# A change to a kernel

A Trainium2 kernel in raw Bass for eight cores. Each change is traced through the code before it is run; then its result is given, and at the end why.

## The inputs

The reference program's inputs, by name, type and shape, before any split over the cores:

~~~text
L0_attn_x: float32 [2, 4096, 4096]
L0_attn_Wq: float32 [4096, 4096]
L0_attn_Wk: float32 [128, 4096]
L0_attn_Wv: float32 [128, 4096]
L0_attn_Wo: float32 [4096, 4096]
L0_ffn_base_W: float32 [4096, 4096]
L0_ffn_router_W: float32 [8, 4096]
L0_ffn_lora_A: float32 [8, 4096, 16]
L0_ffn_lora_B: float32 [8, 16, 4096]
~~~

## The kernel

This version passes the check below. Parts that the changes do not touch are left out, as marked.

~~~python
import contextlib
import numpy as np
import concourse.bass as bass
import concourse.mybir as mybir
from concourse.bass_utils import run_bass_kernel_spmd
F32 = mybir.dt.float32
BF16 = mybir.dt.bfloat16
AF = mybir.ActivationFunctionType
ALU = mybir.AluOpType
D = 4096
DH = 128
H = 32
TOWN = 1024
TEXT = 1536
NT = 8
NTX = 12
OC = 512
NSLAB = D // OC
EPS = 1e-5
SCALE = 1.0 / float(np.sqrt(DH))
NCORES = 8
XO = [2, 3, 4, 5, 6, 7, 8, 9, 0, 1, 10, 11]
NQF = 4
UNITS = ([(h, 0) for h in range(NQF)] + [(h, 1) for h in range(NQF)]
         + [(h, f) for h in range(NQF, H) for f in range(2)])
UNIT_AT = {u: n for n, u in enumerate(UNITS)}
NSTEP = 64
GAPS = [5, 5, 3, 5, 4, 2, 4, 3]
LAST_FILL = -(-(len(UNITS) - 2 * NQF) * 32 // sum(GAPS))
GAPS_END = [2, 2, 1, 1, 1, 1, 1, 1]
D_EARLY = 30
BK = [6, 7, 0, 1, 2, 3, 4, 5]
def _rope_cache(S=4096, Dh=DH, base=10000.0):
    inv_freq = 1.0 / base ** (np.arange(0, Dh, 2, dtype=np.float32) / Dh)
    t = np.arange(S, dtype=np.float32)
    f = np.outer(t, inv_freq)
    cos = np.zeros((S, Dh), dtype=np.float32)
    sin = np.zeros((S, Dh), dtype=np.float32)
    cos[:, 0::2] = np.cos(f); cos[:, 1::2] = np.cos(f)
    sin[:, 0::2] = np.sin(f); sin[:, 1::2] = np.sin(f)
    return cos, sin
def _rope_places():
    out = [([], [], []) for _ in range(NSTEP)]
    done, u = 0, 2 * NQF
    for i in range(LAST_FILL):
        for k, n in enumerate(GAPS):
            done += n
            while u < len(UNITS) and done >= 32 * (u - 2 * NQF + 1):
                out[i][0 if k < 2 else 1 if k < 7 else 2].append(u)
                u += 1
    assert u == len(UNITS)
    return out
def build_program():
    nc = bass.Bass("TRN2", target_bir_lowering=False)
    def din(name, shape, dt=F32):
        return nc.dram_tensor(name, list(shape), dt, kind="ExternalInput").ap()
# ... lines 57 to 60 left out
    wo_p = din("wo_p", (32 * 128, D))
    base_p = din("base_p", (32 * 128, D))
    ra_p = din("ra_p", (128, 32 * 136))
    b_all = din("b_all", (128, D))
    cos_o = din("cos_o", (128, TOWN))
    sin_o = din("sin_o", (128, TOWN))
# ... lines 67 to 70 left out
    identity = din("identity", (128, 128))
    out_hbm = nc.dram_tensor("out", [TOWN, D], F32, kind="ExternalOutput").ap()
    x1_dram = nc.dram_tensor("x1_scratch", [TOWN, D], BF16, kind="Internal").ap()
    R1 = 16384 + 64
    R2 = R1 + 65536
    W0 = R2 + 65536
    X0 = W0 + 4 * 8192
    CONST = X0 + 47168
    def sb(name, shape, dt, off):
        return nc.alloc_sbuf_tensor_at(name, list(shape), dt, offset=off)
    ln1T = sb("ln1T", (128, 32, TOWN), BF16, R1)
    y = sb("y", (128, NT, D), BF16, R1)
    xst = [sb(f"xst{i}", (128, D), F32, R2 + 16384 * i) for i in range(2)]
    xt = [sb(f"xt{i}", (128, D), BF16, R2 + 32768 + 8192 * i) for i in range(2)]
    lnh = [sb(f"lnh{i}", (128, 32, 128), BF16, R2 + 49152 + 8192 * i) for i in range(2)]
    attn_T = sb("attn_T", (128, 32, TOWN), BF16, R2)
    ln2T = sb("ln2T", (128, 32, TOWN), BF16, R2)
    woff = [W0 + 8192 * i for i in range(4)] + [X0, X0 + 8192]
    wq_s = [sb(f"wq{i}", (128, 32, 128), BF16, woff[i]) for i in range(4)]
    wp_s = [sb(f"wp{i}", (128, 8, OC), BF16, woff[i]) for i in range(6)]
    wk_s = sb("wk_s", (128, 32, 128), BF16, X0)
    wv_s = sb("wv_s", (128, 32, 128), BF16, X0 + 8192)
    sig = [sb(f"sig{i}", (128, 6, 512), BF16, X0 + 6144 * i) for i in range(2)]
    bl = [sb(f"bl{i}", (128, 2, 2, 128), BF16, X0 + 12288 + 1024 * i) for i in range(2)]
    at1 = [sb(f"at1_{i}", (128, 128), F32, X0 + 14336 + 512 * i) for i in range(2)]
    at2 = [sb(f"at2_{i}", (128, 128), F32, X0 + 15360 + 512 * i) for i in range(2)]
    q_s = [sb(f"q{i}", (128, 2, TOWN), BF16, X0 + 16384 + 4096 * i) for i in range(3)]
    cosh_s = sb("cosh_s", (128, 512), F32, X0 + 16384 + 8192)
    sinh_s = sb("sinh_s", (128, 512), F32, X0 + 16384 + 10240)
    kT = sb("kT", (128, TEXT), BF16, X0 + 28672)
    v1 = sb("v1", (128, NTX, 130), BF16, X0 + 31744)
    coso_s = sb("coso_s", (128, TOWN), F32, X0 + 34880)
    sino_s = sb("sino_s", (128, TOWN), F32, X0 + 38976)
    rt1 = sb("rt1", (128, 512), F32, X0 + 43072)
    rt2 = sb("rt2", (128, 512), F32, X0 + 45120)
    ra_s = sb("ra_s", (128, 32, 136), BF16, X0 + 16384)
    xre = [sb(f"xre{i}", (128, D), BF16, X0 + 25088 + 8192 * i) for i in range(2)]
    brd = [sb(f"brd{i}", (128, OC), BF16, X0 + 41472 + 1024 * i) for i in range(2)]
    midgT = sb("midgT", (128, NT, 128), BF16, X0 + 43520)
    midg = [sb(f"midg{i}", (128, 128), BF16, X0 + 45568 + 256 * i) for i in range(2)]
    bny_a = sb("bny_a", (128, 4, 8, 6), F32, X0 + 46080)
    OST = [X0 + 4096 * i for i in range(4)] + [X0 + 16384, X0 + 20480]
    ost = [sb(f"ost{i}", (128, 1024), F32, OST[i]) for i in range(6)]
    identB = sb("identB", (128, 128), BF16, CONST)
    kbias_s = sb("kbias_s", (128, 24), F32, CONST + 256)
    alpha_s = sb("alpha_s", (128, 4, 2, 2), F32, CONST + 352)
    eps_s = sb("eps_s", (128, 1), F32, CONST + 416)
    bnf = [sb(f"bnf{i}", (128, 8, 6), F32, CONST + 448 + 192 * i) for i in range(2)]
    bny_b = sb("bny_b", (128, 4, 8, 6), F32, CONST + 832)
    small = sb("small", (128, 78), F32, CONST + 1600)
    mv = [small[:, 2 * i:2 * i + 2] for i in range(4)]
    lnv = [small[:, 8 + i:9 + i] for i in range(4)]
    rstd = [small[:, 12 + i:13 + i] for i in range(4)]
    nmr = [small[:, 16 + i:17 + i] for i in range(4)]
    rc4 = small[:, 20:24].rearrange("p (a b) -> p a b", a=2)
    u4 = [small[:, 24 + 4 * i:28 + 4 * i].rearrange("p (a b) -> p a b", a=2) for i in range(2)]
    u12 = [small[:, 32 + 2 * i:34 + 2 * i] for i in range(2)]
    m8 = small[:, 36:44]
    dlg = small[:, 44:52]
    edl = small[:, 52:60]
    gate = small[:, 60:68]
# ... lines 132 to 135 left out
    ps_all = es.enter_context(nc.psum_tensor("ps_all", [128, 4096], F32))
    ps = [ps_all[:, 512 * i:512 * (i + 1)] for i in range(8)]
    psb = [p.bitcast(BF16) for p in ps]
    def bny(t):
        return bny_a[:, t, :, :] if t < 4 else bny_b[:, t - 4, :, :]
    sem = lambda name: nc.alloc_semaphore(name=name)
    s_ident = sem("s_ident")
    s_cst = sem("s_cst")
    s_rope = sem("s_rope")
    s_one = sem("s_one")
    s_x = [[sem(f"s_x{b}{p}") for p in range(2)] for b in range(2)]
    s_wkv = sem("s_wkv")
    s_w = [sem(f"s_w{i}") for i in range(6)]
    s_ra = sem("s_ra")
    s_brd = [sem("s_brd0"), sem("s_brd1")]
    s_xre = [sem("s_xre0"), sem("s_xre1")]
    s_x1w = [sem("s_x1w0"), sem("s_x1w1")]
    s_x1r = [sem("s_x1r0"), sem("s_x1r1")]
    s_out = [sem(f"s_out{i}") for i in range(6)]
    s_ch = sem("s_ch")
    s_var = sem("s_var")
    s_lnl = sem("s_lnl")
    s_rs = sem("s_rs")
    s_nm = sem("s_nm")
    s_apv = sem("s_apv")
    s_aps = sem("s_aps")
    s_t1 = sem("s_t1")
    s_t1e = sem("s_t1e")
    s_kv = sem("s_kv")
    s_kfree = sem("s_kfree")
    s_kr = sem("s_kr")
# ... lines 167 to 177 left out
    s_pev = sem("s_pev")
    s_wf = sem("s_wf")
    s_v1 = sem("s_v1")
    s_r1 = sem("s_r1")
    s_n1 = sem("s_n1")
# ... lines 183 to 185 left out
    s_r2 = sem("s_r2")
    s_ap2 = sem("s_ap2")
    s_t2 = sem("s_t2")
    s_t2e = sem("s_t2e")
    s_rt = sem("s_rt")
    s_dl = sem("s_dl")
    s_ex = sem("s_ex")
    s_mg = sem("s_mg")
    s_mt = sem("s_mt")
    s_mte = sem("s_mte")
    s_ymm = sem("s_ymm")
    s_yev = sem("s_yev")
    s_vf = sem("s_vf")
    s_rf = sem("s_rf")
    s_nf = sem("s_nf")
    s_apf = sem("s_apf")
    s_fadd = sem("s_fadd")
    def x_at(k):
        return 16 * (k // 2 + 1)
    def w_head(h):
        return 16 * (h // 4 + 1)
    def w_piece(p):
        return 16 * ((8 if p % 6 < 4 else 0) + p // 6 + 1)
    def last_unit(h):
        return UNIT_AT[(h, 1)]
    def ln_of(d, k):
        if k < 8:
            return ln1T[:, d, k * 128:(k + 1) * 128]
        return lnh[k & 1][:, d, :]
    def sync_body(e):
        def x_tile(k):
            if k >= 2:
                e.wait_ge(s_apv, k - 1)
                e.wait_ge(s_aps, k - 1)
            for p in range(2):
                e.dma_start(out=xst[k & 1][:, 2048 * p:2048 * (p + 1)],
                            in_=x_ext[XO[k] * 128:(XO[k] + 1) * 128, 2048 * p:2048 * (p + 1)]
                            ).then_inc(s_x[k & 1][p], 16)
# ... lines 224 to 235 left out
            e.wait_ge(s_add, t + 1)
            e.dma_start(out=x1_dram[t * 128:(t + 1) * 128, :], in_=y[:, t, :]).then_inc(s_x1w[t & 1], 16)
        for t in range(2):
            if t == 0:
                e.wait_ge(s_x1w[0], 64)
                e.wait_ge(s_x1w[1], 64)
            e.dma_start(out=xre[t][:, :], in_=x1_dram[t * 128:(t + 1) * 128, :]).then_inc(s_x1r[t], 16)
        for t in range(NT):
            for p in range(4):
                n = 4 * t + p
                e.wait_ge(s_fadd, n + 1)
                e.dma_start(out=out_hbm[t * 128:(t + 1) * 128, 1024 * p:1024 * (p + 1)],
                            in_=ost[n % 6][:, :]).then_inc(s_out[n % 6], 16)
            if t + 2 < NT:
                e.dma_start(out=xre[t & 1][:, :], in_=x1_dram[(t + 2) * 128:(t + 3) * 128, :]
                            ).then_inc(s_x1r[t & 1], 16)
        for i in range(6):
            e.wait_ge(s_out[i], 16 * ((32 - i + 5) // 6))
        e.nop()
    def gpsimd_body(e):
        def head(h):
            e.dma_start(out=wq_s[h % 4].rearrange("p a b -> p (a b)"),
                        in_=wq_p[h * 128:(h + 1) * 128, :]).then_inc(s_w[h % 4], 16)
        def piece(p):
            src = wo_p if p < 32 else base_p
            r = (p % 32) * 128
            if p >= 6:
                s, k = (p - 6) // 4, (p - 6) % 4
                if k < 3:
                    e.wait_ge(s_wf, 3 * s + k + 1)
                elif s < 8:
                    e.wait_ge(s_pmm, 8 * (s + 1))
                else:
                    e.wait_ge(s_ymm, 8 * (s - 7))
            e.dma_start(out=wp_s[p % 6].rearrange("p a b -> p (a b)"),
                        in_=src[r:r + 128, :]).then_inc(s_w[p % 6], 16)
        def rider(s):
            if s >= 2:
                e.wait_ge(s_ymm, 8 * (s - 1))
            e.dma_start(out=brd[s & 1][:, :], in_=b_all[:, s * OC:(s + 1) * OC]).then_inc(s_brd[s & 1], 16)
        def residual(t):
            if t >= 2:
                e.wait_ge(s_add, t - 1)
            e.dma_start(out=xre[t & 1][:, :], in_=x_ext[(t + 2) * 128:(t + 3) * 128, :]
                        ).then_inc(s_xre[t & 1], 16)
        e.dma_start(out=identB[:, :], in_=identity[:, :]).then_inc(s_ident, 16)
        e.wait_ge(s_x[0][1], x_at(0))
        e.dma_start(out=wk_s.rearrange("p a b -> p (a b)"), in_=wk_p[:, :]).then_inc(s_wkv, 16)
        e.dma_start(out=wv_s.rearrange("p a b -> p (a b)"), in_=wv_p[:, :]).then_inc(s_wkv, 16)
        for h in range(NQF):
            e.wait_ge(s_x[h & 1][1], x_at(h + 2))
            head(h)
        for h in range(4, H):
            e.wait_ge(s_q, last_unit(h - 4) + 1)
            head(h)
        for p in range(4):
            e.wait_ge(s_q, last_unit(28 + p) + 1)
            piece(p)
        e.wait_ge(s_at, NSTEP)
        piece(4)
        piece(5)
        e.dma_start(out=ra_s.rearrange("p a b -> p (a b)"), in_=ra_p[:, :]).then_inc(s_ra, 16)
        rider(0)
        rider(1)
        residual(0)
        residual(1)
        for p in range(6, 34):
            piece(p)
        for t in range(2, 5):
            residual(t)
        for p in range(34, 38):
            piece(p)
        for t in range(5, NT):
            residual(t)
        for p in range(38, 64):
            piece(p)
            s = (p - 38) // 4 + 2
            if (p - 38) % 4 == 3 and s < NSLAB:
                rider(s)
    def tensor_body(e):
        def q_units(units):
            for h, f in units:
                u = UNIT_AT[(h, f)]
                bank = ps[6 + (u & 1)]
                if u >= 2:
                    e.wait_ge(s_qf, u - 1)
                if f == 0:
                    e.wait_ge(s_w[h % 4], w_head(h))
                if u in (0, NQF):
                    e.wait_ge(s_t1e, 16 * (f + 1))
                for d in range(32):
                    m = e.matmul(bank[:, :], wq_s[h % 4][:, d, :], ln1T[:, d, 512 * f:512 * (f + 1)],
                                 start=(d == 0), stop=(d == 31))
                    if d == 31:
                        m.then_inc(s_q)
                    yield
        def fill(gen, n):
            for _ in range(n):
                next(gen, None)
# ... lines 335 to 376 left out
        def scores(i, j):
            hp, c = i // 4, i % 4
            n = 6 * i + j
            if j == 0 and c == 0:
                e.wait_ge(s_qr, last_unit(2 * hp + 1) + 1)
            if n >= 3:
                e.wait_ge(s_sig, n - 2)
            e.matmul(ps[n % 3].rearrange("p (h q) -> p h q", h=2),
                     kT[:, 256 * c + 128 * j:256 * c + 128 * j + 128],
                     q_s[hp % 3][:, :, 256 * c:256 * c + 256], start=True, stop=True).then_inc(s_sc)
        def av(i, h):
            c = i % 4
# ... lines 389 to 401 left out
        def at_transposes(i):
            e.wait_ge(s_bl, 4 * (i + 1))
            if i >= 1:
                e.wait_ge(s_ate, i)
            for h in range(2):
                for qh in range(2):
                    n = 2 * h + qh
                    m = e.transpose(psb[5][:, n * 128:(n + 1) * 128], bl[i & 1][:, h, qh, :], identB[:, :])
            m.then_inc(s_at)
        def o_mm(s, t, d):
            p = 4 * s + d // 8
            if t == 0 and d % 8 == 0:
                e.wait_ge(s_w[p % 6], w_piece(p))
            if d == 0 and s > 0:
                e.wait_ge(s_pev, 8 * (s - 1) + t + 1)
            m = e.matmul(ps[BK[t]][:, :], attn_T[:, d, t * 128:(t + 1) * 128], wp_s[p % 6][:, d % 8, :],
                         start=(d == 0), stop=(d == 31))
            if d == 31:
                m.then_inc(s_pmm)
            elif t == 7 and d % 8 == 7:
                m.then_inc(s_wf)
        def o_early(t):
            if t < 2:
                e.wait_ge(s_qf, len(UNITS))
            for d in range(D_EARLY):
                if d == 0 or d == 28:
                    e.wait_ge(s_ate, 56 if d == 0 else 60)
                o_mm(0, t, d)
                yield
        def o_first_two():
            yield from o_early(0)
            yield from o_early(1)
# ... lines 434 to 485 left out
        def t2_fill(r, f):
            i = 4 * r + f
            if f == 0:
                e.wait_ge(s_ap2, r + 1)
            e.wait_ge(s_pev, 56 + (i & 1) + 1) if i < 2 else e.wait_ge(s_t2e, i - 1)
            for j in range(8):
                d = 8 * f + j
                m = e.transpose(psb[6 + (i & 1)][:, j * 128:(j + 1) * 128], y[:, r, d * 128:(d + 1) * 128],
                                identB[:, :])
            m.then_inc(s_t2)
        def router(r):
            e.wait_ge(s_t2e, 4 * (r + 1))
            if r == 0:
                e.wait_ge(s_ra, 16)
                e.wait_ge(s_pev, 56 + 3)
            else:
                e.wait_ge(s_mg, r)
            for d in range(32):
                m = e.matmul(ps[0][:, 0:136], ln2T[:, d, r * 128:(r + 1) * 128], ra_s[:, d, :],
                             start=(d == 0), stop=(d == 31))
            m.then_inc(s_rt)
        def mid_transpose(r):
            e.wait_ge(s_mg, r + 1)
            e.wait_ge(s_pev, 56 + 4) if r == 0 else e.wait_ge(s_mte, r)
            e.transpose(psb[1][:, 0:128], midg[r & 1][:, :], identB[:, :]).then_inc(s_mt)
        def b_bank(s, t):
            return ps[2 + t % 4] if s == 0 else ps[BK[t]]
        def b_mm(s, t, d):
            p = 32 + 4 * s + d // 8
            if t == 0 and d % 8 == 0:
                e.wait_ge(s_w[p % 6], w_piece(p))
            if d == 0:
                if s == 0:
                    e.wait_ge(s_pev, 56 + 5 + t) if t < 4 else e.wait_ge(s_yev, t - 3)
                elif s == 1:
                    e.wait_ge(s_yev, 8)
                else:
                    e.wait_ge(s_yev, 8 * (s - 1) + t + 1)
            m = e.matmul(b_bank(s, t)[:, :], ln2T[:, d, t * 128:(t + 1) * 128], wp_s[p % 6][:, d % 8, :],
                         start=(d == 0), stop=False)
            if t == 7 and d % 8 == 7 and d < 31:
                m.then_inc(s_wf)
        def b_rider(s, t):
            if t == 0:
                e.wait_ge(s_brd[s & 1], 16 * (s // 2 + 1))
            if s == 0:
                e.wait_ge(s_mte, t + 1)
            e.matmul(b_bank(s, t)[:, :], midgT[:, t, :], brd[s & 1][:, :],
                     start=False, stop=True).then_inc(s_ymm)
        for t in range(NT):
            for d in range(32):
                o_mm(NSLAB - 1, t, d)
            if t == 4:
                for f in range(4):
# ... lines 540 to 547 left out
        for t in range(NT):
            r = t + 2
            for d in range(8):
                b_mm(0, t, d)
            if r < NT:
                t2_fill(r, 0)
                t2_fill(r, 1)
            for d in range(8, 16):
                b_mm(0, t, d)
            if r < NT:
                t2_fill(r, 2)
            for d in range(16, 24):
                b_mm(0, t, d)
            if r < NT:
                t2_fill(r, 3)
            for d in range(24, 32):
                b_mm(0, t, d)
            if r < NT:
                router(r)
            if t + 1 < NT:
                mid_transpose(t + 1)
            b_rider(0, t)
        for s in range(1, NSLAB - 1):
            for k in range(4):
                for t in range(NT):
                    for d in range(8 * k, 8 * k + 8):
                        b_mm(s, t, d)
                    if k == 3:
                        b_rider(s, t)
        for t in range(NT):
            for d in range(32):
                b_mm(NSLAB - 1, t, d)
            b_rider(NSLAB - 1, t)
    def vector_body(e):
        ch = 0
        def step(inst):
            nonlocal ch
            inst.then_inc(s_ch)
            ch += 1
        def k_rope(k):
            kb = ps[2 + (k & 1)]
            own = k < 8
            c0 = (k if own else k - 8) * 128
            cs, sn = (coso_s, sino_s) if own else (cosh_s, sinh_s)
            e.wait_ge(s_kv, k + 1)
            if k == 0:
# ... lines 594 to 600 left out
        def q_rope(u):
            h, f = UNITS[u]
            bank = ps[6 + (u & 1)]
            c0 = 512 * f
            hp = h // 2
            if hp >= 3:
                e.wait_ge(s_sc, 6 * (4 * (hp - 3) + 4))
            e.wait_ge(s_q, u + 1)
            e.tensor_mul(rt1[:, :], bank[:, :], coso_s[:, c0:c0 + 512])
            e.tensor_mul(rt2[0:64, :], bank[64:128, :], sino_s[64:128, c0:c0 + 512])
            e.tensor_mul(rt2[64:128, :], bank[0:64, :], sino_s[0:64, c0:c0 + 512]).then_inc(s_qf)
            e.wait_ge(s_qf, u + 1)
            e.tensor_add(q_s[hp % 3][:, h & 1, c0:c0 + 512], rt1[:, :], rt2[:, :]).then_inc(s_qr)
# ... lines 614 to 618 left out
        for k in range(NTX + 2):
            if k < NTX:
                p, b = k & 1, xst[k & 1]
                for j in range(8):
                    if j % 4 == 0:
                        e.wait_ge(s_x[p][j // 4], x_at(k))
                    m = e.bn_stats(bnf[p][:, j, :], b[:, j * 512:(j + 1) * 512])
                step(m)
                e.wait_ge(s_ch, ch)
                e.bn_aggr(mv[p][:, :], bnf[p][:, :, :]).then_inc(s_var)
            if k >= 2:
                k_rope(k - 2)
            if k < NTX:
                e.wait_ge(s_rs, k + 1)
                e.tensor_scalar(nmr[p][:, :], mv[p][:, 0:1], rstd[p][:, :], -1.0,
                                ALU.mult, ALU.mult).then_inc(s_nm)
                if k >= 2:
                    e.wait_ge(s_t1, 4 * (k - 1))
                e.tensor_scalar(xt[p][:, 0:2048], b[:, 0:2048], mv[p][:, 0:1], rstd[p][:, :],
                                ALU.subtract, ALU.mult).then_inc(s_apv)
            if 5 <= k:
# ... lines 640 to 646 left out
        def blend(i, h):
# ... lines 648 to 650 left out
            e.wait_ge(s_av, n + 1)
            step(e.reciprocal(rc4[:, :, :], sums))
            e.wait_ge(s_ch, ch)
            step(e.tensor_mul(u4[w][:, :, :], rc4[:, :, :], alpha_s[:, c, :, :]))
            e.wait_ge(s_ch, ch)
            step(e.tensor_add(u12[w][:, :], u4[w][:, :, 0], u4[w][:, :, 1]))
            for qh in range(2):
                step(e.tensor_scalar(at1[qh][:, :], ps[3 + qh][:, 0:128], u4[w][:, qh, 0:1], None, ALU.mult))
            for qh in range(2):
                e.wait_ge(s_ch, ch - 1 + qh)
                step(e.scalar_tensor_tensor(at2[qh][:, :], ps[3 + qh][:, 129:257], u12[w][:, qh:qh + 1],
                                            at1[qh][:, :], ALU.mult, ALU.add))
            if h == 0 and i >= 2:
                e.wait_ge(s_at, i - 1)
            for qh in range(2):
                e.wait_ge(s_ch, ch - 1 + qh)
                e.scalar_tensor_tensor(bl[i & 1][:, h, qh, :], ps[3 + qh][:, 258:386], u4[w][:, qh, 1:2],
                                       at2[qh][:, :], ALU.mult, ALU.add).then_inc(s_bl)
        e.wait_ge(s_cst, 32)
# ... lines 670 to 678 left out
        def y_stats(s, t):
            e.wait_ge(s_pev, 8 * s + t + 1)
            step(e.bn_stats(bny(t)[:, s, :], y[:, t, s * OC:(s + 1) * OC]))
        for s in range(NSLAB - 1):
            for t in range(NT):
                y_stats(s, t)
        def choose(r):
            lg = ps[0][:, 128:136]
            e.wait_ge(s_rt, r + 1)
            step(e.max(m8[:, :], lg))
            e.wait_ge(s_ch, ch)
            e.tensor_scalar(dlg[:, :], lg, m8[:, 0:1], None, ALU.subtract).then_inc(s_dl)
            e.wait_ge(s_ex, r + 1)
            step(e.scalar_tensor_tensor(gate[:, :], lg, m8[:, 1:2], edl[:, :], ALU.is_ge, ALU.mult))
            e.wait_ge(s_ch, ch)
            step(e.reduce_sum(gsum[:, :], gate[:, :], mybir.AxisListType.X))
            e.wait_ge(s_ch, ch)
            step(e.reciprocal(rgs[:, :], gsum[:, :]))
            e.wait_ge(s_ch, ch)
            step(e.tensor_scalar(w8[:, :], gate[:, :], rgs[:, :], 2.0, ALU.mult, ALU.mult))
            e.wait_ge(s_ch, ch)
            if r >= 2:
                e.wait_ge(s_mt, r - 1)
            e.tensor_mul(midg[r & 1].rearrange("p (a b) -> p a b", a=8),
                         ps[0][:, 0:128].rearrange("p (a b) -> p a b", a=8),
                         w8[:, :].unsqueeze(2).broadcast_to([128, 8, 16])).then_inc(s_mg)
        for t in range(NT + 1):
            p = t & 1
            if t < NT:
                y_stats(NSLAB - 1, t)
                e.wait_ge(s_ch, ch)
                e.bn_aggr(mv[p][:, :], bny(t)).then_inc(s_v1)
            if t >= 1:
                u = t - 1
                e.wait_ge(s_ap1, u + 1)
                e.wait_ge(s_xre[u & 1], 16 * (u // 2 + 1))
                e.tensor_add(y[:, u, :], y[:, u, :], xre[u & 1][:, :]).then_inc(s_add)
            if t < NT:
                e.wait_ge(s_r1, t + 1)
                e.tensor_scalar(nmr[p][:, :], mv[p][:, 0:1], rstd[p][:, :], -1.0,
                                ALU.mult, ALU.mult).then_inc(s_n1)
            if t >= 1:
                e.wait_ge(s_add, u + 1)
                for j in range(8):
                    m = e.bn_stats(bnf[u & 1][:, j, :], y[:, u, j * 512:(j + 1) * 512])
                step(m)
                e.wait_ge(s_ch, ch)
                e.bn_aggr(mv[2 + (u & 1)][:, :], bnf[u & 1][:, :, :]).then_inc(s_v2)
                e.wait_ge(s_r2, u + 1)
                e.wait_ge(s_x1w[u & 1], 16 * (u // 2 + 1))
                e.tensor_scalar(y[:, u, :], y[:, u, :], mv[2 + (u & 1)][:, 0:1], rstd[2 + (u & 1)][:, :],
                                ALU.subtract, ALU.mult).then_inc(s_ap2)
            if t >= 3:
                choose(t - 3)
        choose(6)
        choose(7)
        def z_stats(s, t):
            e.wait_ge(s_yev, 8 * s + t + 1)
            step(e.bn_stats(bny(t)[:, s, :], y[:, t, s * OC:(s + 1) * OC]))
        for s in range(NSLAB - 1):
            for t in range(NT):
                z_stats(s, t)
        def last_add(t, p):
            n = 4 * t + p
            e.wait_ge(s_apf, n + 1)
            if p == 0:
                e.wait_ge(s_x1r[t & 1], 16 * (t // 2 + 1))
            o = ost[n % 6]
            e.tensor_add(o[:, :], o[:, :], xre[t & 1][:, 1024 * p:1024 * (p + 1)]).then_inc(s_fadd)
        for t in range(NT + 1):
            p = t & 1
            if t < NT:
                z_stats(NSLAB - 1, t)
                e.wait_ge(s_ch, ch)
                e.bn_aggr(mv[p][:, :], bny(t)).then_inc(s_vf)
            if t >= 1:
                last_add(t - 1, 0)
            if t < NT:
                e.wait_ge(s_rf, t + 1)
                e.tensor_scalar(nmr[p][:, :], mv[p][:, 0:1], rstd[p][:, :], -1.0,
                                ALU.mult, ALU.mult).then_inc(s_nf)
            if t >= 1:
                for q in range(1, 4):
                    last_add(t - 1, q)
    def scalar_body(e):
        nln = 0
        def rstd_of(i):
            nonlocal nln
            e.activation(out=lnv[i][:, :], in_=mv[i][:, 1:2], func=AF.Ln, bias=eps_s[:, :]).then_inc(s_lnl)
            nln += 1
            e.wait_ge(s_lnl, nln)
            return e.activation(out=rstd[i][:, :], in_=lnv[i][:, :], func=AF.Exp, scale=-0.5)
        e.wait_ge(s_one, 1)
        for k in range(NTX + 1):
            if k < NTX:
# ... lines 774 to 777 left out
                if k >= 2:
                    e.wait_ge(s_t1, 4 * (k - 1))
                e.activation(out=xt[p][:, 2048:4096], in_=xst[p][:, 2048:4096], func=AF.Identity,
                             scale=rstd[p][:, :], bias=nmr[p][:, :]).then_inc(s_aps)
                for f in range(4):
                    i = 4 * k + f
                    dst = (ln1T[:, 8 * f:8 * f + 8, k * 128:(k + 1) * 128] if k < 8
                           else lnh[k & 1][:, 8 * f:8 * f + 8, :])
                    if k >= 10 and f == 0:
                        e.wait_ge(s_kv, k - 1)
                    e.wait_ge(s_t1, i + 1)
                    e.activation(out=dst, in_=psb[i & 1].rearrange("p (a b) -> p a b", a=8),
                                 func=AF.Copy).then_inc(s_t1e)
            if k >= 1:
                e.wait_ge(s_kv, k)
                e.activation(out=v1[:, XO[k - 1], 1:129], in_=ps[4 + ((k - 1) & 1)][:, 0:128],
                             func=AF.Copy).then_inc(s_ve)
        def sigmoid(i, j):
            n = 6 * i + j
            c = i % 4
            if j == 0 and i >= 2:
                e.wait_ge(s_av, 2 * (i - 1))
            e.wait_ge(s_sc, n + 1)
            e.activation(out=sig[i & 1][:, j, :], in_=ps[n % 3], func=AF.Sigmoid, scale=SCALE,
                         bias=kbias_s[:, c * 6 + j:c * 6 + j + 1]).then_inc(s_sig)
        def at_evict(i):
            hp, c = i // 4, i % 4
            e.wait_ge(s_at, i + 1)
            e.activation(out=attn_T[:, 2 * hp:2 * hp + 2, 256 * c:256 * c + 256],
                         in_=psb[5][:, 0:512].rearrange("p (h q) -> p h q", h=2),
                         func=AF.Copy).then_inc(s_ate)
        e.wait_ge(s_cst, 32)
        for j in range(6):
# ... lines 811 to 821 left out
        def o_evict(s, t):
            e.wait_ge(s_pmm, 8 * s + t + 1)
            e.activation(out=y[:, t, s * OC:(s + 1) * OC], in_=ps[BK[t]], func=AF.Copy).then_inc(s_pev)
        def norm1(t):
            p = t & 1
            e.wait_ge(s_v1, t + 1)
            rstd_of(p).then_inc(s_r1)
            e.wait_ge(s_n1, t + 1)
            e.activation(out=y[:, t, :], in_=y[:, t, :], func=AF.Identity, scale=rstd[p][:, :],
                         bias=nmr[p][:, :]).then_inc(s_ap1)
        def norm2(t):
            e.wait_ge(s_v2, t + 1)
            rstd_of(2 + (t & 1)).then_inc(s_r2)
        def t2_evict(r):
            for f in range(4):
                i = 4 * r + f
                e.wait_ge(s_t2, i + 1)
                e.activation(out=ln2T[:, 8 * f:8 * f + 8, r * 128:(r + 1) * 128],
                             in_=psb[6 + (i & 1)].rearrange("p (a b) -> p a b", a=8),
                             func=AF.Copy).then_inc(s_t2e)
        def expo(r):
            e.wait_ge(s_dl, r + 1)
            e.activation(out=edl[:, :], in_=dlg[:, :], func=AF.Exp).then_inc(s_ex)
        def mid_evict(r):
            e.wait_ge(s_mt, r + 1)
            e.activation(out=midgT[:, r, :], in_=psb[1][:, 0:128], func=AF.Copy).then_inc(s_mte)
        def z_evict(s, t):
            bank = ps[2 + t % 4] if s == 0 else ps[BK[t]]
            e.wait_ge(s_ymm, 8 * s + t + 1)
            e.activation(out=y[:, t, s * OC:(s + 1) * OC], in_=bank, func=AF.Copy).then_inc(s_yev)
        for s in range(NSLAB - 1):
            for t in range(NT):
                o_evict(s, t)
        L = NSLAB - 1
        o_evict(L, 0)
        norm1(0)
        o_evict(L, 1)
        o_evict(L, 2)
        norm1(1)
        o_evict(L, 3)
        norm2(0)
        o_evict(L, 4)
# ... lines 864 to 873 left out
        for i in range(4, NT + 1):
# ... lines 875 to 877 left out
            if i >= 5:
                z_evict(0, i - 5)
            t2_evict(i - 2)
            norm2(i - 1)
            expo(i - 3)
        mid_evict(5)
        z_evict(0, 4)
        t2_evict(7)
        expo(6)
        mid_evict(6)
        z_evict(0, 5)
        expo(7)
        mid_evict(7)
        z_evict(0, 6)
        z_evict(0, 7)
        for s in range(1, NSLAB - 1):
            for t in range(NT):
                z_evict(s, t)
        for t in range(NT):
            p = t & 1
            z_evict(NSLAB - 1, t)
            e.wait_ge(s_vf, t + 1)
            rstd_of(p).then_inc(s_rf)
            e.wait_ge(s_nf, t + 1)
            for q in range(4):
                n = 4 * t + q
                if n >= 6:
                    e.wait_ge(s_out[n % 6], 16 * (n // 6))
                e.activation(out=ost[n % 6][:, :], in_=y[:, t, 1024 * q:1024 * (q + 1)], func=AF.Identity,
                             scale=rstd[p][:, :], bias=nmr[p][:, :]).then_inc(s_apf)
    block = nc.Block()
    with block:
        block.sync(sync_body)
        block.gpsimd(gpsimd_body)
        block.tensor(tensor_body)
        block.vector(vector_body)
        block.scalar(scalar_body)
    es.close()
    return nc
def _pieces(wT):
    return np.ascontiguousarray(wT.reshape(4, 8, 128, 8, 512).transpose(3, 0, 2, 1, 4).reshape(32 * 128, D))
def _host_inputs(inputs):
    x = np.asarray(inputs["L0_attn_x"])
    Wq = np.asarray(inputs["L0_attn_Wq"]); Wk = np.asarray(inputs["L0_attn_Wk"])
    Wv = np.asarray(inputs["L0_attn_Wv"]); Wo = np.asarray(inputs["L0_attn_Wo"])
    baseW = np.asarray(inputs["L0_ffn_base_W"]); routerW = np.asarray(inputs["L0_ffn_router_W"])
    loraA = np.asarray(inputs["L0_ffn_lora_A"]); loraB = np.asarray(inputs["L0_ffn_lora_B"])
    wq_p = np.ascontiguousarray(Wq.reshape(H, 128, 32, 128).transpose(0, 3, 2, 1).reshape(H * 128, D))
    wk_p = np.ascontiguousarray(Wk.reshape(128, 32, 128).transpose(2, 1, 0).reshape(128, D))
    wv_p = np.ascontiguousarray(Wv.reshape(128, 32, 128).transpose(2, 1, 0).reshape(128, D))
    wo_p = _pieces(Wo.T)
    base_p = _pieces(baseW.T)
    ra = np.concatenate([loraA.transpose(1, 0, 2).reshape(D, 128), routerW.T], axis=1)
    ra_p = np.ascontiguousarray(ra.reshape(32, 128, 136).transpose(1, 0, 2).reshape(128, 32 * 136))
    b_all = np.ascontiguousarray(loraB.reshape(128, D))
    cos, sin = _rope_cache()
    sinx = np.concatenate([sin[:, 64:], -sin[:, :64]], axis=1)
    identity = np.eye(128, dtype=np.float32)
    lin = np.linspace(0.0, 1.0, 256, dtype=np.float32)
    in_maps = []
    for core in range(NCORES):
        b, q = core // 4, core % 4
        t0 = 1024 * q
        lo = max(0, t0 - 256); hi = min(4096, t0 + 1280)
        rows = slice(lo - (t0 - 256), hi - (t0 - 256))
        x_ext_a = np.zeros((TEXT, D), dtype=np.float32)
        x_ext_a[rows] = x[b, lo:hi]
        cosk = np.zeros((TEXT, DH), dtype=np.float32)
        sink = np.zeros((TEXT, DH), dtype=np.float32)
        cosk[rows] = cos[lo:hi]
        sink[rows] = sinx[lo:hi]
        own = slice(256, 1280)
        halo = np.r_[0:256, 1280:1536]
        kbias_a = np.zeros((128, 24), dtype=np.float32)
        if q == 3:
            kbias_a[:, 3 * 6 + 4] = -30000.0
            kbias_a[:, 3 * 6 + 5] = -30000.0
        alpha_a = np.zeros((128, 4, 2, 2), dtype=np.float32)
        for c in range(4):
            a = lin.copy()
            if q == 0 and c == 0:
                a = np.ones(256, dtype=np.float32)
            for qh in range(2):
                alpha_a[:, c, qh, 0] = 1.0 - a[qh * 128:(qh + 1) * 128]
                alpha_a[:, c, qh, 1] = a[qh * 128:(qh + 1) * 128]
        in_maps.append({
            "x_ext": x_ext_a, "wq_p": wq_p, "wk_p": wk_p, "wv_p": wv_p, "wo_p": wo_p,
            "base_p": base_p, "ra_p": ra_p, "b_all": b_all,
            "cos_o": np.ascontiguousarray(cosk[own].T), "sin_o": np.ascontiguousarray(sink[own].T),
            "cos_h": np.ascontiguousarray(cosk[halo].T), "sin_h": np.ascontiguousarray(sink[halo].T),
            "kbias": kbias_a, "alphas": alpha_a.reshape(128, 16), "identity": identity,
        })
    return in_maps
def kernel(**inputs):
    in_maps = _host_inputs(inputs)
    nc = build_program()
    res = run_bass_kernel_spmd(nc, in_maps, core_ids=list(range(NCORES)))
    out = np.empty((2, 4096, D), dtype=np.float32)
    for core in range(NCORES):
        b, q = core // 4, core % 4
        out[b, 1024 * q:1024 * (q + 1)] = res.results[core]["out"]
    return out
~~~

## The check

Each version is built for the chip and then run in the instruction-level simulator with its race detector on. The run must end, and the outputs must be finite and agree with the reference within bounds. A version can fail by a data race, a semaphore race, a deadlock, NaN or inf, wrong values, a read of memory that it has not written, or a refusal by the build. The simulator fills memory that was never written with NaN and refuses most reads of bytes that still belong to an earlier tile.

## Change 1, to the kernel above

~~~diff
--- before.py
+++ after.py
@@ -29,6 +29,8 @@
 LAST_FILL = -(-(len(UNITS) - 2 * NQF) * 32 // sum(GAPS))
 GAPS_END = [2, 2, 1, 1, 1, 1, 1, 1]
 D_EARLY = 30
+NFULL = 6
+ZC = 3328
 BK = [6, 7, 0, 1, 2, 3, 4, 5]
 def _rope_cache(S=4096, Dh=DH, base=10000.0):
     inv_freq = 1.0 / base ** (np.arange(0, Dh, 2, dtype=np.float32) / Dh)
@@ -80,6 +82,7 @@
         return nc.alloc_sbuf_tensor_at(name, list(shape), dt, offset=off)
     ln1T = sb("ln1T", (128, 32, TOWN), BF16, R1)
     y = sb("y", (128, NT, D), BF16, R1)
+    zt = sb("zt", (128, NT, ZC), BF16, R1)
     xst = [sb(f"xst{i}", (128, D), F32, R2 + 16384 * i) for i in range(2)]
     xt = [sb(f"xt{i}", (128, D), BF16, R2 + 32768 + 8192 * i) for i in range(2)]
     lnh = [sb(f"lnh{i}", (128, 32, 128), BF16, R2 + 49152 + 8192 * i) for i in range(2)]
@@ -88,6 +91,7 @@
     woff = [W0 + 8192 * i for i in range(4)] + [X0, X0 + 8192]
     wq_s = [sb(f"wq{i}", (128, 32, 128), BF16, woff[i]) for i in range(4)]
     wp_s = [sb(f"wp{i}", (128, 8, OC), BF16, woff[i]) for i in range(6)]
+    wh_s = [sb(f"wh{i}", (128, 16, OC // 2), BF16, woff[i]) for i in range(6)]
     wk_s = sb("wk_s", (128, 32, 128), BF16, X0)
     wv_s = sb("wv_s", (128, 32, 128), BF16, X0 + 8192)
     sig = [sb(f"sig{i}", (128, 6, 512), BF16, X0 + 6144 * i) for i in range(2)]
@@ -108,15 +112,15 @@
     brd = [sb(f"brd{i}", (128, OC), BF16, X0 + 41472 + 1024 * i) for i in range(2)]
     midgT = sb("midgT", (128, NT, 128), BF16, X0 + 43520)
     midg = [sb(f"midg{i}", (128, 128), BF16, X0 + 45568 + 256 * i) for i in range(2)]
-    bny_a = sb("bny_a", (128, 4, 8, 6), F32, X0 + 46080)
-    OST = [X0 + 4096 * i for i in range(4)] + [X0 + 16384, X0 + 20480]
-    ost = [sb(f"ost{i}", (128, 1024), F32, OST[i]) for i in range(6)]
+    bny_a = sb("bny_a", (128, 4, 9, 6), F32, X0 + 46080)
+    OST = [R1 + 53248 + 4096 * i for i in range(3)] + [X0 + 16384, X0 + 20480]
+    ost = [sb(f"ost{i}", (128, 1024), F32, OST[i]) for i in range(5)]
     identB = sb("identB", (128, 128), BF16, CONST)
     kbias_s = sb("kbias_s", (128, 24), F32, CONST + 256)
     alpha_s = sb("alpha_s", (128, 4, 2, 2), F32, CONST + 352)
     eps_s = sb("eps_s", (128, 1), F32, CONST + 416)
     bnf = [sb(f"bnf{i}", (128, 8, 6), F32, CONST + 448 + 192 * i) for i in range(2)]
-    bny_b = sb("bny_b", (128, 4, 8, 6), F32, CONST + 832)
+    bny_b = sb("bny_b", (128, 4, 9, 6), F32, CONST + 704)
     small = sb("small", (128, 78), F32, CONST + 1600)
     mv = [small[:, 2 * i:2 * i + 2] for i in range(4)]
     lnv = [small[:, 8 + i:9 + i] for i in range(4)]
@@ -151,7 +155,7 @@
     s_xre = [sem("s_xre0"), sem("s_xre1")]
     s_x1w = [sem("s_x1w0"), sem("s_x1w1")]
     s_x1r = [sem("s_x1r0"), sem("s_x1r1")]
-    s_out = [sem(f"s_out{i}") for i in range(6)]
+    s_out = [sem(f"s_out{i}") for i in range(5)]
     s_ch = sem("s_ch")
     s_var = sem("s_var")
     s_lnl = sem("s_lnl")
@@ -195,6 +199,9 @@
     s_mte = sem("s_mte")
     s_ymm = sem("s_ymm")
     s_yev = sem("s_yev")
+    s_ta = sem("s_ta")
+    s_tb = sem("s_tb")
+    s_tfree = sem("s_tfree")
     s_vf = sem("s_vf")
     s_rf = sem("s_rf")
     s_nf = sem("s_nf")
@@ -245,12 +252,12 @@
                 n = 4 * t + p
                 e.wait_ge(s_fadd, n + 1)
                 e.dma_start(out=out_hbm[t * 128:(t + 1) * 128, 1024 * p:1024 * (p + 1)],
-                            in_=ost[n % 6][:, :]).then_inc(s_out[n % 6], 16)
+                            in_=ost[n % 5][:, :]).then_inc(s_out[n % 5], 16)
             if t + 2 < NT:
                 e.dma_start(out=xre[t & 1][:, :], in_=x1_dram[(t + 2) * 128:(t + 3) * 128, :]
                             ).then_inc(s_x1r[t & 1], 16)
-        for i in range(6):
-            e.wait_ge(s_out[i], 16 * ((32 - i + 5) // 6))
+        for i in range(5):
+            e.wait_ge(s_out[i], 16 * ((32 - i + 4) // 5))
         e.nop()
     def gpsimd_body(e):
         def head(h):
@@ -261,7 +268,9 @@
             r = (p % 32) * 128
             if p >= 6:
                 s, k = (p - 6) // 4, (p - 6) % 4
-                if k < 3:
+                if p == 63:
+                    e.wait_ge(s_ymm, 8 * (NFULL + 1))
+                elif k < 3:
                     e.wait_ge(s_wf, 3 * s + k + 1)
                 elif s < 8:
                     e.wait_ge(s_pmm, 8 * (s + 1))
@@ -567,17 +576,50 @@
             if t + 1 < NT:
                 mid_transpose(t + 1)
             b_rider(0, t)
-        for s in range(1, NSLAB - 1):
+        for s in range(1, NFULL):
             for k in range(4):
                 for t in range(NT):
                     for d in range(8 * k, 8 * k + 8):
                         b_mm(s, t, d)
                     if k == 3:
                         b_rider(s, t)
+        for k in range(2):
+            p = 56 + k
+            for t in range(NT):
+                if t == 0:
+                    e.wait_ge(s_w[p % 6], w_piece(p))
+                if k == 0:
+                    e.wait_ge(s_yev, 8 * (NFULL - 1) + t + 1)
+                for d in range(16):
+                    m = e.matmul(ps[BK[t]][:, 0:256], ln2T[:, 16 * k + d, t * 128:(t + 1) * 128],
+                                 wh_s[p % 6][:, d, :], start=(k == 0 and d == 0), stop=False)
+                if k == 0 and t == 7:
+                    m.then_inc(s_wf)
+                if k == 1:
+                    if t == 0:
+                        e.wait_ge(s_brd[0], 16 * 4)
+                    e.matmul(ps[BK[t]][:, 0:256], midgT[:, t, :], brd[0][:, 0:256],
+                             start=False, stop=True).then_inc(s_ymm)
         for t in range(NT):
+            ba, bb = ps[BK[2 * (t % 4)]], ps[BK[2 * (t % 4) + 1]]
+            e.wait_ge(s_yev, 8 * NFULL + 2 * t + 2) if t < 4 else e.wait_ge(s_tfree, t - 3)
             for d in range(32):
-                b_mm(NSLAB - 1, t, d)
-            b_rider(NSLAB - 1, t)
+                p = 58 + d // 8
+                if t == 0 and d % 8 == 0:
+                    e.wait_ge(s_w[p % 6], w_piece(p))
+                e.matmul(ba[:, :], ln2T[:, d, t * 128:(t + 1) * 128], wp_s[p % 6][:, d % 8, :],
+                         start=(d == 0), stop=False)
+            if t == 0:
+                e.wait_ge(s_brd[1], 16 * 4)
+            e.matmul(ba[:, :], midgT[:, t, :], brd[1][:, :], start=False, stop=True).then_inc(s_ta)
+            for d in range(32):
+                p = 62 + d // 16
+                if t == 0 and d % 16 == 0:
+                    e.wait_ge(s_w[p % 6], w_piece(p))
+                e.matmul(bb[:, 0:256], ln2T[:, d, t * 128:(t + 1) * 128], wh_s[p % 6][:, d % 16, :],
+                         start=(d == 0), stop=False)
+            e.matmul(bb[:, 0:256], midgT[:, t, :], brd[0][:, 256:512],
+                     start=False, stop=True).then_inc(s_tb)
     def vector_body(e):
         ch = 0
         def step(inst):
@@ -707,7 +749,7 @@
             if t < NT:
                 y_stats(NSLAB - 1, t)
                 e.wait_ge(s_ch, ch)
-                e.bn_aggr(mv[p][:, :], bny(t)).then_inc(s_v1)
+                e.bn_aggr(mv[p][:, :], bny(t)[:, 0:8, :]).then_inc(s_v1)
             if t >= 1:
                 u = t - 1
                 e.wait_ge(s_ap1, u + 1)
@@ -734,21 +776,26 @@
         choose(7)
         def z_stats(s, t):
             e.wait_ge(s_yev, 8 * s + t + 1)
-            step(e.bn_stats(bny(t)[:, s, :], y[:, t, s * OC:(s + 1) * OC]))
-        for s in range(NSLAB - 1):
+            step(e.bn_stats(bny(t)[:, s, :], zt[:, t, s * OC:min((s + 1) * OC, ZC)]))
+        for s in range(NFULL + 1):
             for t in range(NT):
                 z_stats(s, t)
         def last_add(t, p):
             n = 4 * t + p
             e.wait_ge(s_apf, n + 1)
+            if p == 3:
+                e.wait_ge(s_tfree, t + 1)
             if p == 0:
                 e.wait_ge(s_x1r[t & 1], 16 * (t // 2 + 1))
-            o = ost[n % 6]
+            o = ost[n % 5]
             e.tensor_add(o[:, :], o[:, :], xre[t & 1][:, 1024 * p:1024 * (p + 1)]).then_inc(s_fadd)
         for t in range(NT + 1):
             p = t & 1
             if t < NT:
-                z_stats(NSLAB - 1, t)
+                e.wait_ge(s_ta, t + 1)
+                e.bn_stats(bny(t)[:, 7, :], ps[BK[2 * (t % 4)]][:, :])
+                e.wait_ge(s_tb, t + 1)
+                step(e.bn_stats(bny(t)[:, 8, :], ps[BK[2 * (t % 4) + 1]][:, 0:256]))
                 e.wait_ge(s_ch, ch)
                 e.bn_aggr(mv[p][:, :], bny(t)).then_inc(s_vf)
             if t >= 1:
@@ -848,7 +895,8 @@
         def z_evict(s, t):
             bank = ps[2 + t % 4] if s == 0 else ps[BK[t]]
             e.wait_ge(s_ymm, 8 * s + t + 1)
-            e.activation(out=y[:, t, s * OC:(s + 1) * OC], in_=bank, func=AF.Copy).then_inc(s_yev)
+            c1 = min((s + 1) * OC, ZC)
+            e.activation(out=zt[:, t, s * OC:c1], in_=bank[:, 0:c1 - s * OC], func=AF.Copy).then_inc(s_yev)
         for s in range(NSLAB - 1):
             for t in range(NT):
                 o_evict(s, t)
@@ -890,21 +938,29 @@
         mid_evict(7)
         z_evict(0, 6)
         z_evict(0, 7)
-        for s in range(1, NSLAB - 1):
+        for s in range(1, NFULL + 1):
             for t in range(NT):
                 z_evict(s, t)
         for t in range(NT):
             p = t & 1
-            z_evict(NSLAB - 1, t)
             e.wait_ge(s_vf, t + 1)
             rstd_of(p).then_inc(s_rf)
             e.wait_ge(s_nf, t + 1)
             for q in range(4):
                 n = 4 * t + q
-                if n >= 6:
-                    e.wait_ge(s_out[n % 6], 16 * (n // 6))
-                e.activation(out=ost[n % 6][:, :], in_=y[:, t, 1024 * q:1024 * (q + 1)], func=AF.Identity,
-                             scale=rstd[p][:, :], bias=nmr[p][:, :]).then_inc(s_apf)
+                o = ost[n % 5]
+                if n >= 5:
+                    e.wait_ge(s_out[n % 5], 16 * (n // 5))
+                if q < 3:
+                    e.activation(out=o[:, :], in_=zt[:, t, 1024 * q:1024 * (q + 1)], func=AF.Identity,
+                                 scale=rstd[p][:, :], bias=nmr[p][:, :]).then_inc(s_apf)
+                else:
+                    e.activation(out=o[:, 0:256], in_=zt[:, t, 3072:ZC], func=AF.Identity,
+                                 scale=rstd[p][:, :], bias=nmr[p][:, :])
+                    e.activation(out=o[:, 256:768], in_=ps[BK[2 * (t % 4)]], func=AF.Identity,
+                                 scale=rstd[p][:, :], bias=nmr[p][:, :]).then_inc(s_apf)
+                    e.activation(out=o[:, 768:1024], in_=ps[BK[2 * (t % 4) + 1]][:, 0:256], func=AF.Identity,
+                                 scale=rstd[p][:, :], bias=nmr[p][:, :]).then_inc(s_tfree)
     block = nc.Block()
     with block:
         block.sync(sync_body)
@@ -914,8 +970,11 @@
         block.scalar(scalar_body)
     es.close()
     return nc
-def _pieces(wT):
-    return np.ascontiguousarray(wT.reshape(4, 8, 128, 8, 512).transpose(3, 0, 2, 1, 4).reshape(32 * 128, D))
+def _pieces(wT, rows=8):
+    c = D // rows
+    n = wT.shape[1] // c
+    w = wT.reshape(32 // rows, rows, 128, n, c).transpose(3, 0, 2, 1, 4)
+    return np.ascontiguousarray(w.reshape(n * 32 // rows * 128, D))
 def _host_inputs(inputs):
     x = np.asarray(inputs["L0_attn_x"])
     Wq = np.asarray(inputs["L0_attn_Wq"]); Wk = np.asarray(inputs["L0_attn_Wk"])
@@ -926,10 +985,12 @@
     wk_p = np.ascontiguousarray(Wk.reshape(128, 32, 128).transpose(2, 1, 0).reshape(128, D))
     wv_p = np.ascontiguousarray(Wv.reshape(128, 32, 128).transpose(2, 1, 0).reshape(128, D))
     wo_p = _pieces(Wo.T)
-    base_p = _pieces(baseW.T)
+    base_p = np.concatenate([_pieces(baseW[:3072].T), _pieces(baseW[3072:ZC].T, 16),
+                             _pieces(baseW[ZC:3840].T), _pieces(baseW[3840:].T, 16)])
     ra = np.concatenate([loraA.transpose(1, 0, 2).reshape(D, 128), routerW.T], axis=1)
     ra_p = np.ascontiguousarray(ra.reshape(32, 128, 136).transpose(1, 0, 2).reshape(128, 32 * 136))
-    b_all = np.ascontiguousarray(loraB.reshape(128, D))
+    b_all = loraB.reshape(128, D)
+    b_all = np.ascontiguousarray(np.concatenate([b_all[:, :ZC], b_all[:, 3840:], b_all[:, ZC:3840]], axis=1))
     cos, sin = _rope_cache()
     sinx = np.concatenate([sin[:, 64:], -sin[:, :64]], axis=1)
     identity = np.eye(128, dtype=np.float32)
~~~

### Trace

1. The diff in order.
 - `NFULL = 6`, `ZC = 3328`: new constants.
 - `zt`: new view of R1, shape (128, 8, 3328) BF16, over `y`.
 - `wh_s`: six (128, 16, 256) views at the `wp_s` offsets.
 - `bny_a` grows to 9 entries at X0+46080. `ost` has five buffers, three at R1+53248. `bny_b` grows to 9 entries and moves from CONST+832 to CONST+704.
 - `s_out` has five semaphores; `s_ta`, `s_tb`, `s_tfree` are new; the sync stores go modulo 5.
 - `piece(63)` waits on `s_ymm`.
 - Tensor tail: six full slabs, a 256-column half slab, then 768 columns per tile held in PSUM.
 - Vector: the first `bn_aggr` takes `[:, 0:8, :]`; `z_stats` reads `zt`; the last tiles take statistics from PSUM; `last_add` waits on `s_tfree`.
 - Scalar: `z_evict` writes `zt`; the last loop reads `zt` and PSUM.
 - Host: `_pieces` with `rows`, `base_p` and `b_all` reordered.

2. `zt` over `y`. A `y` tile is 8192 B and a `zt` tile is 6656 B. Does `z_evict(0, t)` overwrite a `y` tile still waiting for its transpose? It writes from 6656t: t=1 at 6656 (y[0]), t=4 at 26624 (y[3]), t=7 at 46592..47616 (y[5]). Its wait `s_ymm >= t+1` comes from `b_rider(0, t)`, which follows `t2_fill(t+2)` in TensorE order, and matmuls complete in program order. The target tile never exceeds t, so it has been consumed. Slab 1 onward comes after all eight transposes. `zt` ends at 53248, exactly where `ost[0]` starts, and `ost[2]` ends at 65536.

3. `wh_s` and the pieces. `base_p` has 24 + 2 + 4 + 2 = 32 pieces, so 56, 57 are half-width, 58..61 full and 62, 63 half-width, matching the tensor code. Piece 62 reuses slot 2 of piece 56 and waits `s_wf >= 3*14+0+1 = 43`: 24 from the output projection, 18 from six base slabs, 1 from `if k == 0 and t == 7`. That is 43. Piece 63 waits `s_ymm >= 56`, given by 48 plus the eight half-slab riders. Both match.

4. Riders. `rider(6)` comes after piece 57 and waits `s_ymm >= 40`; slab 4 was the last reader of `brd[0]`. `rider(7)` waits 48, after slab 5. Each `s_brd` reaches 64, as waited. Columns 3072..3584 of `b_all` are now 3072..3328 followed by 3840..4096, and `brd[0]` is read in those halves. The columns agree.

5. PSUM in the tail. Tile t uses banks BK[2(t%4)] and BK[2(t%4)+1]: 6,7 / 0,1 / 2,3 / 4,5. For t=0 the wait is `s_yev >= 50`, the half-slab evictions of banks 6 and 7; for t=3 it is 56. For t=4 the wait is `s_tfree >= 1`, set on Scalar's last read of tile 0. Vector's reads precede that through `s_vf`. Does Vector share a bank with Scalar? Scalar reads tile t only after `s_vf >= t+1`, while Vector moves to the next pair. No collision appears.

6. Could the five-slot output ring deadlock? n=5 (tile 1, q=1) waits for the store of n=0, whose `last_add(0, 0)` sits before Vector's `s_rf` wait at t=1. n=9 needs n=4, `last_add(1, 0)`, placed before the `s_rf` wait at t=2. n=11 needs n=6, which follows `s_nf` at t=2. TensorE tile 5 needs `s_tfree >= 2`, from Scalar tile 1, which needs stores only up to n=2. Final counts for i=0..4 are 7, 7, 6, 6, 6, summing to 32. Nothing waits in a ring.

7. Partial q=3 writes: the first two activations and the last fill 0:256, 256:768, 768:1024. `s_apf` rises once per q, and `last_add(t, 3)` also waits `s_tfree >= t+1`, so the whole buffer is complete.

8. Statistics buffers in bytes. `bny_a` is 4*9*6*4 = 864, ending at X0+46944, below CONST at X0+47168. `bny_b` is also 864, at CONST+704..1568, below `small` at 1600. Below it, `bnf[0]` is CONST+448..640 and `bnf[1]` is CONST+640..832. So bytes 704..832 belong to both `bnf[1]` and `bny_b`. Tile 4's row is 704..920, with 24 B entries; the shared 128 B are its entries 0..4 and the first two words of entry 5.

9. Are the shared bytes live together? `y_stats(s, 4)` for s=0..6 stores tile 4's entries during the projection, before the normalisation loop. In that loop at t=2, u=1, `e.bn_stats(bnf[u & 1][:, j, :], ...)` with j=0..7 writes all of `bnf[1]`, hence 704..832. At t=4, u=3 the same happens again, but before that `bn_aggr(mv[p][:, :], bny(t)[:, 0:8, :])` reads tile 4's row. Entries 0..5 were stored once and only entry 7 is written anew (byte 872). So tile 4's LN1 aggregate reads tile 1's residual statistics for those words. Is this a race? All accesses are on Vector with `s_ch` waits between them, so they are ordered and the corruption is certain. The later z statistics are stored after the last `bnf` use and are sound.

10. What does the aggregate become? The overlap starts 64 B into `bnf[1]`, 16 words, so it is also shifted by four words within the six-word entries. The Trainium skill does not say the entry layout. If an entry is two triples of count, mean and count times variance, then a mean lands as a count (about ±0.09), and a sum of squares (about 512) lands as a mean. Eleven such triples add ±0.09*512*512 each, about ±76000 together, over a true count near 1280. The variance gets a term near ±60, negative in about half the rows. `rstd_of` feeds it to `AF.Ln` with only EPS added, so a negative argument gives NaN. That reaches `rstd`, `y[:, 4, :]`, x1 and the output. If counts were ignored, the mean would instead be enormous and the values merely wrong.

11. Weighing. Buffer reuse, semaphore counts and host layout all close. The certain fault is `bny_b` at CONST+704 over `bnf[1]`, clobbering tile 4's stored statistics. The forecast is a failure by NaN through Ln of a negative variance, with finite wrong values as the alternative.

Verdict before the run: it produces NaN or inf (chance of passing: 4 in 100).

### Result

The version read memory that it had not written, or went out of bounds.

~~~text
RuntimeError: Attempt to read data for sbuf tensor bny_b_111 (id: 74) accessed memory that's potentially conflicting with
  - bnf1_110 (line 82, 
~~~

## Why change 1 failed

Another version passed the same check. Against the failing version:

~~~diff
--- before.py
+++ after.py
@@ -91,7 +91,7 @@
     woff = [W0 + 8192 * i for i in range(4)] + [X0, X0 + 8192]
     wq_s = [sb(f"wq{i}", (128, 32, 128), BF16, woff[i]) for i in range(4)]
     wp_s = [sb(f"wp{i}", (128, 8, OC), BF16, woff[i]) for i in range(6)]
-    wh_s = [sb(f"wh{i}", (128, 16, OC // 2), BF16, woff[i]) for i in range(6)]
+    wh_s = [w.rearrange("p a b -> p (a b)").rearrange("p (a b) -> p a b", a=16) for w in wp_s]
     wk_s = sb("wk_s", (128, 32, 128), BF16, X0)
     wv_s = sb("wv_s", (128, 32, 128), BF16, X0 + 8192)
     sig = [sb(f"sig{i}", (128, 6, 512), BF16, X0 + 6144 * i) for i in range(2)]
@@ -112,15 +112,17 @@
     brd = [sb(f"brd{i}", (128, OC), BF16, X0 + 41472 + 1024 * i) for i in range(2)]
     midgT = sb("midgT", (128, NT, 128), BF16, X0 + 43520)
     midg = [sb(f"midg{i}", (128, 128), BF16, X0 + 45568 + 256 * i) for i in range(2)]
-    bny_a = sb("bny_a", (128, 4, 9, 6), F32, X0 + 46080)
+    bny_a = sb("bny_a", (128, 4, 8, 6), F32, X0 + 46080)
     OST = [R1 + 53248 + 4096 * i for i in range(3)] + [X0 + 16384, X0 + 20480]
     ost = [sb(f"ost{i}", (128, 1024), F32, OST[i]) for i in range(5)]
+    BNZ = [X0 + 46080 + 256 * i for i in range(4)] + [CONST + 832 + 256 * i for i in range(3)] + [X0 + 24576]
+    bnz = [sb(f"bnz{i}", (128, 9, 6), F32, BNZ[i]) for i in range(8)]
     identB = sb("identB", (128, 128), BF16, CONST)
     kbias_s = sb("kbias_s", (128, 24), F32, CONST + 256)
     alpha_s = sb("alpha_s", (128, 4, 2, 2), F32, CONST + 352)
     eps_s = sb("eps_s", (128, 1), F32, CONST + 416)
     bnf = [sb(f"bnf{i}", (128, 8, 6), F32, CONST + 448 + 192 * i) for i in range(2)]
-    bny_b = sb("bny_b", (128, 4, 9, 6), F32, CONST + 704)
+    bny_b = sb("bny_b", (128, 4, 8, 6), F32, CONST + 832)
     small = sb("small", (128, 78), F32, CONST + 1600)
     mv = [small[:, 2 * i:2 * i + 2] for i in range(4)]
     lnv = [small[:, 8 + i:9 + i] for i in range(4)]
@@ -749,7 +751,7 @@
             if t < NT:
                 y_stats(NSLAB - 1, t)
                 e.wait_ge(s_ch, ch)
-                e.bn_aggr(mv[p][:, :], bny(t)[:, 0:8, :]).then_inc(s_v1)
+                e.bn_aggr(mv[p][:, :], bny(t)).then_inc(s_v1)
             if t >= 1:
                 u = t - 1
                 e.wait_ge(s_ap1, u + 1)
@@ -776,7 +778,7 @@
         choose(7)
         def z_stats(s, t):
             e.wait_ge(s_yev, 8 * s + t + 1)
-            step(e.bn_stats(bny(t)[:, s, :], zt[:, t, s * OC:min((s + 1) * OC, ZC)]))
+            step(e.bn_stats(bnz[t][:, s, :], zt[:, t, s * OC:min((s + 1) * OC, ZC)]))
         for s in range(NFULL + 1):
             for t in range(NT):
                 z_stats(s, t)
@@ -793,11 +795,11 @@
             p = t & 1
             if t < NT:
                 e.wait_ge(s_ta, t + 1)
-                e.bn_stats(bny(t)[:, 7, :], ps[BK[2 * (t % 4)]][:, :])
+                e.bn_stats(bnz[t][:, 7, :], ps[BK[2 * (t % 4)]][:, :])
                 e.wait_ge(s_tb, t + 1)
-                step(e.bn_stats(bny(t)[:, 8, :], ps[BK[2 * (t % 4) + 1]][:, 0:256]))
+                step(e.bn_stats(bnz[t][:, 8, :], ps[BK[2 * (t % 4) + 1]][:, 0:256]))
                 e.wait_ge(s_ch, ch)
-                e.bn_aggr(mv[p][:, :], bny(t)).then_inc(s_vf)
+                e.bn_aggr(mv[p][:, :], bnz[t][:, :, :]).then_inc(s_vf)
             if t >= 1:
                 last_add(t - 1, 0)
             if t < NT:
~~~

The message names a read of `bny_b` over bytes of `bnf1`. Per partition, `bnf1` lies at CONST+640..832 and the moved `bny_b` at CONST+704..1568, so 704..832 is shared: 128 bytes at the head of tile 4's row.

`y_stats(s, 4)` stores tile 4's entries for s = 0..6 during the projection. In the norm loop at t = 2, u = 1, `e.bn_stats(bnf[u & 1][:, j, :], ...)` writes all of `bnf1`. At t = 4 only entry 7 is stored, then `bn_aggr(mv[p][:, :], bny(t)[:, 0:8, :])` reads the row. Likely this is the read named: it is the first of `bny_b` to reach those bytes. The rule is the check's: most reads of bytes that still belong to another tensor are refused.

The repair cures it. `bny_b` returns to CONST+832 with eight entries, where `bnf1` ends, and `bn_aggr` takes the whole eight-entry row. Nine-entry statistics move to `bnz`, each written and read under its own name after `bny` is finished. The passing kernel was protected by that same 832.

A chip would be harmed (not run): the code has tile 1's statistics overwrite tile 4's before they are aggregated.

The trace in hindsight. The cause was right, but the predicted outcome was not: the read was refused, so no NaN was reached. Steps 8 and 9 decided it; their 128 bytes, entry 7 at byte 872 and the order at t = 2 and t = 4 recount correctly.

Step 10 guessed the entry layout, and the result does not settle what values would follow. Step 11's "Buffer reuse, semaphore counts and host layout all close" is false: `piece` writes `wp_s`, while the tail reads `wh_s`, a separate tensor at the same offsets that nothing writes. Step 3 checked slots and counts but not names. That read would likely be refused next (not run); the passing version makes `wh_s` a rearranged view of `wp_s`.

To carry over. When a change enlarges or moves a hand-placed SBUF tensor, add up its end and its neighbours' ends in bytes and follow who last wrote any shared bytes; for a second tensor at the same offset, check that something writes it under the name that is read.
